# A change to a kernel

A Trainium2 kernel in Tile for eight cores. Each change is traced through the code before it is run; then its result is given, and at the end why.

## The inputs

From the reference program:

~~~python
kernel_name = 'mk_sandwich_d1_jaxref_r8_140a74'
~~~

The reference program's inputs, by name, type and shape, before any split over the cores:

~~~text
L0_attn_x: bfloat16 [2, 1024, 128]
L0_attn_wq: bfloat16 [128, 1024]
L0_attn_wk_down: bfloat16 [128, 64]
L0_attn_wv_down: bfloat16 [128, 64]
L0_attn_wk_up: bfloat16 [32, 128]
L0_attn_wv_up: bfloat16 [32, 128]
L0_attn_wo: bfloat16 [1024, 128]
L0_ffn_gate_weight: bfloat16 [32, 128]
L0_ffn_gate_bias: bfloat16 [32]
L0_ffn_w_gate: bfloat16 [32, 128, 64]
L0_ffn_w_up: bfloat16 [32, 128, 64]
L0_ffn_w_down: bfloat16 [32, 64, 128]
L0_ffn_shared_w_gate: bfloat16 [128, 64]
L0_ffn_shared_w_up: bfloat16 [128, 64]
L0_ffn_shared_w_down: bfloat16 [64, 128]
L0_ffn_anchor_w_gate: bfloat16 [16, 128, 32]
L0_ffn_anchor_w_up: bfloat16 [16, 128, 32]
L0_ffn_anchor_w_down: bfloat16 [16, 32, 128]
~~~

## The kernel

This version passes the check below.

~~~python
import re
from concourse import mybir
A = mybir.AluOpType
F = mybir.ActivationFunctionType
ENG = mybir.EngineType
BF = mybir.dt.bfloat16
F32 = mybir.dt.float32
I32 = mybir.dt.int32
U32 = mybir.dt.uint32
BIG = 3.0e38
NT = 1
LO, HI = 1.0e-25, 1.0e25
EPS = 1e-5
FILL = 0.6
SWITCH = {"full": 109, "row": 45, "col": 109, "c64": 109}
LNSET = "natural_log_exp_and_others"
SILUSET = "silu_and_others"
ORDER = """
40d 38d 24p 41d 22p 39d 25a 17d 26p 42d 28p 23a 18d 36p 27d 43a 29a 19d 30p 32p3 20d 44a 31d 45d 33a 34p 37a 68d 46p4 69d 70d 47a 51p 35a 67d 53p 21d
71d 48p2 52a 54d 72a 55p3 49d 50a 73a 56d 57p 74d 62p1 79d 58a 75p7 80d 76d 81d 77p 63a 82d 59d 87p 78d 83p 88a 60p 84d 61p 132p 64d 91a 85p 133a 96p
92g 136p 86d 65p 97d 89d 94p 98d 66p 137a 90p 100d 140p 99d 95d 93p1 141a 101p 144p 112d 102d 113d 103p1 114p 104d 145a 148p 115d 105p 116p 106d 134p
149a 117d 138p 121d 139p 153p 118d 135p 119d 120g 107p 154a 150d 157p 108d 122d 142p 126d 158a 123d 143p 125d 146p 124g 151p 155d 161a 152p 159d 147p
156p 128d 163a 109d 127d 160p 129g 162p 110d 130p6 164d 131d 165d 199g 184p 211p 111d 166p 185a 217p 213a 186d 167d 207p 200d 188d 168p 201p 208p 187g
169d 216p 209a 189d 170d 212p 190d 171d 173d 218a 224p3 172g 210d 214a 220p 174d 229p2 178d 226a 175d 225p 177d 176g 221p7 219d 231a 222a 215g 179d
227a 230p2 191d 180d 182p6 192d 183d 232d 181g 238p 223d 267p 239a 268p 269a 263p 240d 193d 258p 242d 270a 241g 281p 194d 262p 228g 243d 195d 257p2
265a 244d 196d 245d 197d 282p7 260a 246d 198d 247d 202d 271g 248d 264a 203p 273p 249d 250d 204d 278p 259a 251d 266d 205p3 252d 206a 261d 272p 275a
234g 285p 233d 253p 277p1 254a 237d 274a 286p 235d 255p3 283a 236d 276g 256a 287p5 284d 279a 291d 288p 293d 302a 296p 289p 292d 294g 290p 280d 297p
298p 303d 299p 295d 300p 304d 301p 307d 305a 309d 306a 310d 308d 311a 313d 312a 314d
"""
class Plan:
    def __init__(self):
        self.ops = []
        self.keys = []
    def readers_of(self, i, key):
        n = 0
        for r, w in self.keys[i + 1:]:
            n += key in r
            if key in w:
                break
        return n
    def op(self, eng, cost, fn, r=(), w=(), after=0, boost=0, cfg="full"):
        self.ops.append((eng if isinstance(eng, dict) else {eng: cost}, fn))
        self.keys.append((r, w))
def input_shard_spec():
    return {"L0_attn_x": ("core_a", None, None)}
def kernel(tc, ins, outs):
    nc = tc.nc
    out = outs[0]
    V, S, G, T = nc.vector, nc.scalar, nc.gpsimd, nc.tensor
    p = {k.replace("L0_attn_", "").replace("L0_ffn_", ""): v for k, v in ins.items()}
    with tc.sbuf_pool(name="c", bufs=1) as cp, tc.psum_pool(name="ps", bufs=1) as pp:
        made = {}
        def ct(shape, dt, name):
            if name not in made:
                made[name] = cp.tile(shape, dt, name=name)
            return made[name]
        nbank = [0]
        def bank(b, shape, dt, name):
            nbank[0] += 1
            return pp.tile(shape, dt, name=f"{name}{nbank[0]}", offset=2048 * b)
        S.preload_act_table_set(LNSET)
        x = [ct([128, 4, 128], BF, f"x{h}") for h in range(2)]
        xsrc = p["x"][0].rearrange("(k p) f -> p k f", p=128)
        pidt = ct([128, 1], U32, "pidt")
        wq = [ct([128, 4, 128], BF, f"wq{a}") for a in range(2)]
        wkd = ct([128, 64], BF, "wkd")
        wvd = ct([128, 64], BF, "wvd")
        wku = ct([32, 128], BF, "wku")
        wvu = ct([32, 128], BF, "wvu")
        wo = ct([128, 8, 128], BF, "wo")
        gwn = ct([32, 128], BF, "gwn")
        biasb = ct([128, 32], BF, "biasb")
        nc.sync.dma_start(out=x[0][:], in_=xsrc[:, 0:4, :])
        wqv = p["wq"].rearrange("f (a h d) -> a f h d", a=2, h=4)
        nc.sync.dma_start(out=wq[0][:], in_=wqv[0])
        nc.sync.dma_start(out=wq[1][:], in_=wqv[1])
        nc.sync.dma_start(out=pidt[:], in_=nc.partition_id_tensor[:].to_broadcast([128, 1]))
        nc.sync.dma_start(out=wku[:], in_=p["wk_up"][:, :])
        nc.sync.dma_start(out=wkd[:], in_=p["wk_down"][:, :])
        nc.sync.dma_start(out=x[1][:], in_=xsrc[:, 4:8, :])
        nc.sync.dma_start(out=wvd[:], in_=p["wv_down"][:, :])
        nc.sync.dma_start(out=wvu[:], in_=p["wv_up"][:, :])
        nc.sync.dma_start(out=wo[:], in_=p["wo"].rearrange("(h d) o -> d h o", h=8))
        nc.sync.dma_start(out=gwn[:], in_=p["gate_weight"][:, :])
        nc.sync.dma_start(out=biasb[:], in_=p["gate_bias"][:].unsqueeze(0).to_broadcast([128, 32]))
        gw = ct([128, 2688], BF, "gw")
        uw = ct([128, 2688], BF, "uw")
        wd = ct([128, 21, 128], BF, "wd")
        G.memset(gw[:, 2624:2688], 0.0)
        G.memset(uw[:, 2624:2688], 0.0)
        G.memset(wd[64:128, 20, :], 0.0)
        for t, nm in ((gw, "gate"), (uw, "up")):
            nc.sync.dma_start(out=t[:, 0:2048].rearrange("f (e i) -> f e i", e=32), in_=p["w_" + nm].rearrange("e h i -> h e i"))
        for t, nm in ((gw, "gate"), (uw, "up")):
            nc.sync.dma_start(out=t[:, 2048:2560].rearrange("f (e i) -> f e i", e=16), in_=p["anchor_w_" + nm].rearrange("e h i -> h e i"))
            nc.sync.dma_start(out=t[:, 2560:2624], in_=p["shared_w_" + nm][:, :])
        nc.sync.dma_start(out=wd[:, 0:16, :], in_=p["w_down"].rearrange("e i h -> (e i) h").rearrange("(q c) h -> q c h", c=16))
        nc.sync.dma_start(out=wd[:, 16:20, :], in_=p["anchor_w_down"].rearrange("e i h -> (e i) h").rearrange("(q c) h -> q c h", c=4))
        nc.sync.dma_start(out=wd[0:64, 20, :], in_=p["shared_w_down"][:, :])
        def chunk_cols(w_, c):
            if c < 16:
                return w_[:, 0:2048].rearrange("f (q c) -> f q c", c=16)[:, :, c]
            if c < 20:
                return w_[:, 2048:2560].rearrange("f (q c) -> f q c", c=4)[:, :, c - 16]
            return w_[:, 2560:2688]
        P = Plan()
        op = P.op
        ident = ct([128, 128], BF, "ident")
        zt = ct([128, 128], BF, "zt")
        cen = ct([128, 128], BF, "cen")
        dio = ct([128, 32], F32, "dio")
        mhalf = ct([128, 1], F32, "mhalf")
        epst = ct([128, 1], F32, "epst")
        vv = [ct([128, 4, 2, 34], BF, f"vv{h}") for h in range(2)]
        pdiag = [ct([128, 8, 128], BF, f"pdiag{d}") for d in range(4)]
        gs = [ct([128, 2, 8], F32, f"gs{t}") for t in range(2)]
        ones = ct([128, 1], F32, "ones")
        V.memset(ones[:], 1.0)
        V.memset(zt[:], 0.0)
        V.memset(ident[:], 0.0)
        V.memset(epst[:], EPS)
        V.memset(cen[:], -1.0 / 128)
        V.memset(mhalf[:], -0.5)
        for d in range(1, 4):
            V.memset(pdiag[d][:, :, 0:32 * d], 0.0)
        G.iota(dio[:], pattern=[[-4, 32]], base=0, channel_multiplier=1, allow_small_or_imprecise_dtypes=True)
        G.affine_select(out=ident[:], in_=ident[:], compare_op=A.not_equal, fill=1.0, base=0, pattern=[[-1, 128]], channel_multiplier=1)
        G.affine_select(out=cen[:], in_=cen[:], compare_op=A.not_equal, fill=127.0 / 128, base=0, pattern=[[-1, 128]], channel_multiplier=1)
        for h in range(2):
            G.memset(vv[h][:, :, :, 32:33], 1.0)
            G.memset(gs[h][:, :, 4:8], -BIG)
        spread = [[ct([128, 128], BF, f"spread{k}{a}") for a in range(2)] for k in range(NT)]
        part = ct([128, 128], BF, "part")
        def band(t, first, width, value):
            G.memset(t[:], value)
            G.affine_select(out=t[:], in_=t[:], compare_op=A.is_ge, fill=0.0, base=width * first, pattern=[[1, 128]], channel_multiplier=-width)
            G.affine_select(out=t[:], in_=t[:], compare_op=A.is_ge, fill=0.0, base=width - 1 - width * first, pattern=[[-1, 128]], channel_multiplier=width)
        for k in range(NT):
            band(spread[k][0], 64 * k, 4, 1.0)
            band(spread[k][1], 64 * k + 32, 8, 0.1)
            band(part, 64 * k + 48, 8, 0.1)
            G.tensor_tensor(spread[k][1][:], spread[k][1][:], part[:], A.add)
        def load(name, t):
            op("dma", 1, lambda: None, w=[name], after=t)
        for t in range(2):
            V.memset(ct([128, 2, 64], BF, f"cwm{t}")[:], 0.0)
        load("pid", 3650)
        load("ident", 1650)
        load("cen", 1900)
        load("x0", 2870)
        load("wq0", 3250)
        load("wq1", 3650)
        load("wku", 3950)
        load("wkd", 4250)
        load("x1", 5050)
        load("wvd", 4850)
        load("wvu", 5000)
        load("wo", 6500)
        load("gwn", 6600)
        load("biasb", 6700)
        load("gw", 14000)
        load("uw", 15000)
        load("wd", 17200)
        ji = ct([128, 1], U32, "ji")
        jf = ct([128, 1], F32, "jf")
        sel = ct([128, 32], BF, "sel")
        msk = ct([128, 32], BF, "msk")
        cap = ct([128, 32], BF, "cap")
        op("dve", 70, lambda: V.tensor_single_scalar(ji[:], pidt[:], 3, A.bitwise_and), ["pid"], ["ji"])
        op("dve", 70, lambda: V.tensor_copy(jf[:], ji[:]), ["ji"], ["jf"])
        op("dve", 146, lambda: V.tensor_scalar(sel[:], dio[:], jf[:], None, A.is_equal), ["jf"], ["sel"])
        op("dve", 146, lambda: V.tensor_scalar(cap[:], dio[:], jf[:], None, A.is_le), ["jf"], ["cap"])
        op("dve", 146, lambda: V.tensor_scalar(msk[:], dio[:], jf[:], -1.0e30, A.is_gt, A.mult), ["jf"], ["msk"])
        def evac(dst, src, cost_dve, cost_act, r, w, only=None):
            ch = {"dve": cost_dve, "act": cost_act}
            if only:
                ch = {only: ch[only]}
            box = []
            def fn(e):
                (V.tensor_copy if e == "dve" else S.copy)(dst(), src())
            fn.engine = True
            op(ch, 0, fn, r, w)
        tl = {}
        def alloc(key, b, shape, dt):
            tl[key] = bank(b, shape, dt, key)
            return tl[key]
        wqT = [ct([128, 2, 128], BF, f"wqT{a}") for a in range(4)]
        upk = ct([128, 32], BF, "upk")
        upv = ct([128, 32], BF, "upv")
        wkc = ct([128, 64], BF, "wkc")
        wvc = ct([128, 64], BF, "wvc")
        wqk = ct([128, 4, 64], BF, "wqk")
        wvo = ct([128, 2, 128], BF, "wvo")
        gwT = ct([128, 32], BF, "gwT")
        def mm_wqT(a):
            ps = alloc(f"wqT{a}", a, [128, 2, 128], F32)
            for h in range(2):
                T.matmul(ps[:, h, :], lhsT=wq[a // 2][:, 2 * (a % 2) + h, :], rhs=cen[:], start=True, stop=True)
        for a in range(4):
            op("pe", 215, lambda a=a: mm_wqT(a), [f"wq{a // 2}", "cen"], [f"b{a}"])
            evac(lambda a=a: wqT[a][:], lambda a=a: tl[f"wqT{a}"][:], 331, 264, [f"b{a}"], [f"wqT{a}"])
        def turn(key, b, src, n):
            ps = alloc(key, b, [128, n], BF)
            T.transpose(ps[:], src[:], ident[0:n, 0:n])
        op("pe", 27, lambda: turn("upk", 7, wku, 32), ["wku", "ident"], ["b7"], cfg="row")
        evac(lambda: upk[:], lambda: tl["upk"][:], 81, 100, ["b7"], ["upk"])
        def mm_cen(key, b, src):
            ps = alloc(key, b, [128, 64], F32)
            T.matmul(ps[:], lhsT=cen[:], rhs=src[:], start=True, stop=True)
        op("pe", 60, lambda: mm_cen("wkc", 4, wkd), ["wkd", "cen"], ["b4"])
        evac(lambda: wkc[:], lambda: tl["wkc"][:], 130, 120, ["b4"], ["wkc"])
        def mm_wqk():
            ps = alloc("wqk", 7, [128, 4, 2, 32], F32)
            for h in range(8):
                T.matmul(ps[:, h % 4, h // 4, :], lhsT=wqT[h // 2][:, h % 2, :], rhs=upk[:], start=True, stop=True)
        op("pe", 195, mm_wqk, ["wqT0", "wqT1", "wqT2", "wqT3", "upk"], ["b7"])
        def wqk_out(e):
            dst, src = wqk[:].rearrange("f a b -> f (a b)"), tl["wqk"][:].rearrange("f a b c -> f (a b c)")
            if e == "dve":
                V.tensor_scalar(dst, src, 128.0 ** -0.5, None, A.mult)
            else:
                S.activation(dst, src, F.Copy, scale=128.0 ** -0.5)
        wqk_out.engine = True
        op({"dve": 331, "act": 264}, 0, wqk_out, ["b7"], ["wqk"])
        xT = [ct([128, 512], BF, f"xT{h}") for h in range(2)]
        kT = [ct([128, 256], BF, f"kT{h}") for h in range(2)]
        rstd = [ct([128, 4], F32, f"rstd{h}") for h in range(2)]
        selr = [ct([128, 4, 32], BF, f"selr{h}") for h in range(2)]
        qx = [ct([128, 128], BF, f"qx{h}") for h in range(2)]
        qlat = [ct([128, 4, 128], BF, "qlat1")] * 2
        qlatp = [ct([128, 2, 128], BF, f"qlat0{a}") for a in range(2)]
        def qlat_of(t, r, h0, n, q0):
            if t == 1:
                return qlat[1][r, h0:h0 + n, q0:128]
            return qlatp[h0 // 2][r, h0 % 2:h0 % 2 + n, q0:128]
        xc = [ct([128, 128], F32, f"xc{h}") for h in range(2)]
        xve = [ct([128, 1], F32, f"xve{h}") for h in range(2)]
        xmv = [ct([128, 2], F32, f"xmv{h}") for h in range(2)]
        xs6 = [ct([128, 6], F32, f"xs6{h}") for h in range(2)]
        mv4 = [ct([128, 4, 2], F32, f"mv4{h}") for h in range(2)]
        st4 = [ct([128, 4, 6], F32, f"st4{h}") for h in range(2)]
        lnv = [ct([128, 4], F32, f"lnv{h}") for h in range(2)]
        def mm_xT(h, b):
            ps = alloc(f"xT{h}", b, [128, 512], BF)
            for k in range(4):
                T.transpose(ps[:, 128 * k:128 * k + 128], (x[0] if h == 0 else xh)[:, k, :], ident[:])
        def mm_qx(h, b):
            ps = alloc(f"qx{h}", b, [128, 128], F32)
            for k in range(4):
                T.matmul(ps[:, 32 * k:32 * k + 32], lhsT=x[h][:, k, :], rhs=selr[h][:, k, :], start=True, stop=True)
        def mm_ql(h, b):
            ps = [alloc(f"ql{h}", b, [128, 4, 128], F32)] * 2
            if h == 0:
                ps[1] = alloc("qlx", 7, [128, 4, 128], F32)
            for i in range(4):
                for k in range(2):
                    T.matmul(ps[i // 2][64 * k:64 * k + 64, i, :], lhsT=wqk[:, i, :], rhs=qx[h][:], start=True, stop=True, tile_position=(0, 64 * k))
        def mm_kT(h, b):
            ps = alloc(f"kT{h}", b, [128, 256], F32)
            for k in range(2):
                T.matmul(ps[64 * k:64 * k + 64, :], lhsT=wkc[:], rhs=xT[h][:, 256 * k:256 * k + 256], start=True, stop=True, tile_position=(0, 64 * k))
        def mm_v(h, b):
            ps = alloc(f"v{h}", b, [128, 4, 64], F32)
            for k in range(4):
                T.matmul(ps[:, k, :], lhsT=xT[h][:, 128 * k:128 * k + 128], rhs=wvc[:], start=True, stop=True)
        def v_scale(h):
            V.tensor_tensor(vv[h][:, :, :, 0:32], tl[f"v{h}"][:].rearrange("p k (a l) -> p k a l", a=2), rstd[h][:].unsqueeze(2).unsqueeze(3).to_broadcast([128, 4, 2, 32]), A.mult)
        def mm_xr(h, b):
            ps = alloc(f"xr{h}", b, [128, 128], F32)
            for k in range(4):
                T.matmul(ps[32 * k:32 * k + 32, :], lhsT=sel[:], rhs=x[h][:, k, :], start=True, stop=True, tile_position=(0, 32 * k))
        def aggr(h):
            for k in range(4):
                V.bn_aggr(out=mv4[h][:, k, :], in_=st4[h][:, k, :])
        xh = ct([128, 4, 128], BF, "xh")
        def x_side(h, bx, bq, bl, bk, bv):
            def turn_x():
                op("pe", 430 if h == 0 else 264, lambda: mm_xT(h, bx), [f"x{h}" if h == 0 else "xh", "ident"], [f"b{bx}"])
                evac(lambda: xT[h][:], lambda: tl[f"xT{h}"][:], 331, 478, [f"b{bx}"], [f"xT{h}"], only="dve" if h else None)
            def norm_x(k):
                op("dve", 163, lambda: V.tensor_scalar(xh[:, k, :], x[1][:, k, :], rstd[1][:, k:k + 1], None, A.mult), ["x1", "rstd1"], [f"xh{k}", "xh"])
            if h == 0:
                turn_x()
            for k in range(4):
                op("dve", 202, lambda k=k: V.bn_stats(out=st4[h][:, k, :], in_=x[h][:, k, :]), [f"x{h}"], [f"st4{h}{k}"])
            op("dve", 300, lambda: aggr(h), [f"st4{h}{k}" for k in range(4)], [f"mv4{h}"])
            op("act", 190, lambda: S.activation(lnv[h][:], mv4[h][:, :, 1], F.Ln, bias=epst[:]), [f"mv4{h}", "TAB"], [f"lnv{h}"])
            op("act", 97, lambda: S.activation(rstd[h][:], lnv[h][:], F.Exp, scale=-0.5), [f"lnv{h}", "TAB"], [f"rstd{h}"])
            op("dve", 202, lambda: V.tensor_tensor(selr[h][:], sel[:].unsqueeze(1).to_broadcast([128, 4, 32]), rstd[h][:].unsqueeze(2).to_broadcast([128, 4, 32]), A.mult), ["sel", f"rstd{h}"], [f"selr{h}"])
            op("pe", 95, lambda: mm_qx(h, bq), [f"x{h}", f"selr{h}"], [f"b{bq}"])
            evac(lambda: qx[h][:], lambda: tl[f"qx{h}"][:], 198, 158, [f"b{bq}"], [f"qx{h}"])
            op("pe", 230, lambda: mm_ql(h, bl), ["wqk", f"qx{h}"], [f"b{bl}"] + ([] if h else ["b7"]), cfg="c64")
            if h:
                evac(lambda: qlat[h][:], lambda: tl[f"ql{h}"][:], 598, 478, [f"b{bl}"], [f"qlat{h}"], only="dve")
            else:
                for a in range(2):
                    evac(lambda a=a: qlatp[a][:], lambda a=a: tl["qlx" if a else "ql0"][:, 2 * a:2 * a + 2, :], 331, 264, ["b7" if a else f"b{bl}"], [f"qlat0{a}"])
            if h == 1:
                for k in range(4):
                    norm_x(k)
                turn_x()
            op("pe", 95 if h == 0 else 131, lambda: mm_kT(h, bk), ["wkc", f"xT{h}"], [f"b{bk}"], cfg="c64")
            evac(lambda: kT[h][:], lambda: tl[f"kT{h}"][:], 331, 264, [f"b{bk}"], [f"kT{h}"], only="dve" if h else None)
        def v_side(h, bv):
            op("pe", 135, lambda: mm_v(h, bv), [f"xT{h}", "wvc"], [f"b{bv}"])
            if h == 0:
                op("dve", 335, lambda: v_scale(h), [f"b{bv}", f"rstd{h}"], ["vv00", "vv01"])
            else:
                op("dve", 331, lambda: V.tensor_copy(vv[1][:, :, :, 0:32], tl["v1"][:].rearrange("p k (a l) -> p k a l", a=2)), [f"b{bv}"], ["vv10", "vv11"])
        open6 = [0]
        def fill(n):
            if open6[0]:
                return
            warm = bank(6, [128, 128], F32, "warm")
            for _ in range(n):
                T.matmul(warm[:], lhsT=zt[:], rhs=zt[:], start=True, stop=True)
        FILLS = (1, 1, 0, 0, 2, 2, 2, 2, 1, 0, 0, 0)
        steps = [(0, k) for k in range(4)] + [(1, k) for k in range(8)]
        pr = {}
        for t, kb in steps:
            pr[t, kb] = pdiag[kb - 4 * t] if kb >= 4 * t else ct([128, 8, 128], BF, f"pr{t}{kb}")
        def PE_MASK(t, d):
            return t == 1 and d == 3
        def dims(t, kb):
            d = kb - 4 * t
            q0 = max(0, 32 * d)
            return d, q0, 128 - q0
        first_col = {(t, 4 * t + 3): 256 for t in range(2)}
        def score(t, kb, b):
            d, q0, w = dims(t, kb)
            c0 = first_col.get((t, kb), 0)
            if c0:
                ps = tl[f"s{t}{kb}"] = tl[f"s{t}{kb - 1}"]
            else:
                ps = alloc(f"s{t}{kb}", b, [128, 2, 512], F32)
            sv = ps[:, :, c0:c0 + 4 * w].rearrange("p a (h q) -> p a h q", h=4)
            for kv in range(2):
                r = 64 * (kb % 4 // 2) + 32 * kv
                r = slice(r, r + 32)
                c = 128 * (kb % 2)
                n = 4 if t else 2
                for h0 in range(0, 4, n):
                    T.matmul(sv[:, kv, h0:h0 + n, :], lhsT=kT[kb // 4][r, c:c + 128], rhs=qlat_of(t, r, h0, n, q0), start=h0 == 0, stop=not (d >= 0 and PE_MASK(t, d)), skip_group_check=d >= 0)
            if d >= 0 and PE_MASK(t, d):
                for kv in range(2):
                    T.matmul(sv[:, kv, :, 0:32], lhsT=ident[:], rhs=msk[:].unsqueeze(1).to_broadcast([128, 4, 32]), start=False, stop=True, skip_group_check=True)
        def expo(t, kb):
            d, q0, w = dims(t, kb)
            c0 = first_col.get((t, kb), 0)
            ps = tl[f"s{t}{kb}"]
            dst = pr[t, kb][:].rearrange("p (a h) q -> p a h q", a=2)
            sc = rstd[0][:, kb:kb + 1] if kb < 4 else 1.0
            if w == 128:
                S.activation(dst.rearrange("p a h q -> p a (h q)"), ps[:], F.Exp, scale=sc)
            else:
                S.activation(dst[:, :, :, q0:128], ps[:, :, c0:c0 + 4 * w].rearrange("p a (h q) -> p a h q", a=2, h=4), F.Exp, scale=sc)
        def mask(t, kb, e):
            d, q0, w = dims(t, kb)
            p_ = pr[t, kb]
            (V if e == "dve" else G).tensor_tensor(p_[:, :, q0:q0 + 32], p_[:, :, q0:q0 + 32], cap[:].unsqueeze(1).to_broadcast([128, 8, 32]), A.mult)
        def mix(t, kb):
            if kb == 0:
                alloc(f"acc{t}", 4, [128, 8, 33], F32)
            for h in range(8):
                T.matmul(tl[f"acc{t}"][:, h, :], lhsT=pr[t, kb][:, h, :], rhs=vv[kb // 4][:, kb % 4, h // 4, 0:33],
                         start=kb == 0 and h == 0, stop=kb == 4 * t + 3, skip_group_check=True)
        def attend(i):
            t, kb = steps[i]
            d, q0, w = dims(t, kb)
            b = (0, 2, 0, 0, 2, 0, 2, 0, 2, 0, 2, 2)[i]
            pm = d >= 0 and PE_MASK(t, d)
            prk = f"pd{d}" if d >= 0 else f"pr{t}{kb}"
            if d == 2:
                pm2 = PE_MASK(t, 3)
                op("pe", 2.05 * 96 + (200 if pm2 else 0), lambda: (score(t, kb, b), score(t, kb + 1, b)), [f"kT{kb // 4}"] + (["qlat1"] if t else ["qlat00", "qlat01"]) + (["msk", "ident"] if pm2 else []), [f"b{b}", f"b{b + 1}"], cfg="row>full" if pm2 else "row")
            elif d != 3:
                op("pe", 2.05 * w, lambda: score(t, kb, b), [f"kT{kb // 4}"] + (["qlat1"] if t else ["qlat00", "qlat01"]), [f"b{b}", f"b{b + 1}"], cfg="row")
            op("act", (144 if kb < 4 else 51) + 6.67 * w, lambda: expo(t, kb), [f"b{b}", f"b{b + 1}", "rstd0", "TAB"], [prk])
            if d >= 0 and not pm:
                def fn(e):
                    mask(t, kb, e)
                fn.engine = True
                op({"pool": 625, "dve": 202}, 0, fn, [prk, "cap"], [prk])
            op("pe", 205, lambda: mix(t, kb), [prk, f"vv{kb // 4}0", f"vv{kb // 4}1", f"fl{i - 2}"] + (["b4"] if kb else []), ["b4", f"mix{i}"])
            n = FILLS[i]
            if n:
                op("pe", 66 * n, lambda: fill(n), [f"mix{i}"], [f"fl{i}"])
        def stats(t, nm, src, key, bankkey, act=False):
            s6 = ct([128, 6], F32, f"s6{nm}{t}")
            mv = ct([128, 2], F32, f"mv{nm}{t}")
            ve = ct([128, 1], F32, f"ve{nm}{t}")
            r = ct([128, 1], F32, f"r{nm}{t}")
            op("dve", 200, lambda: V.bn_stats(out=s6[:], in_=src()), [bankkey], [f"s6{nm}{t}"])
            op("dve", 75, lambda: V.bn_aggr(out=mv[:], in_=s6[:]), [f"s6{nm}{t}"], [f"mv{nm}{t}"])
            if act:
                op("act", 190, lambda: S.activation(ve[:], mv[:, 1:2], F.Ln, bias=epst[:]), [f"mv{nm}{t}", "TAB3"], [f"ve{nm}{t}"])
                op("act", 97, lambda: S.activation(r[:], ve[:], F.Exp, scale=-0.5), [f"ve{nm}{t}", "TAB3"], [f"r{nm}{t}"])
                return mv, r
            op("dve", 70, lambda: V.tensor_scalar(ve[:], mv[:, 1:2], EPS, None, A.add), [f"mv{nm}{t}"], [f"ve{nm}{t}"])
            op("pool", 505, lambda: G.tensor_tensor(r[:], ve[:], mhalf[:], A.pow), [f"ve{nm}{t}"], [f"r{nm}{t}"])
            return mv, r
        xnT = [ct([128, 128], BF, f"xnT{t}") for t in range(2)]
        x1c = [ct([128, 128], F32, f"x1c{t}") for t in range(2)]
        rec = ct([128, 2, 8], F32, "rec")
        def chain(t, guarded=False):
            yn = ct([128, 8, 32], BF, f"yn{t}")
            yT = ct([128, 2, 128], BF, f"yT{t}")
            x1 = ct([128, 128], F32, f"x1{t}")
            mr = ct([128, 1], F32, f"mr{t}")
            xn = ct([128, 128], BF, f"xn{t}")
            a = f"acc{t}"
            if not guarded:
                op("dve", 115, lambda: V.reciprocal(rec[:, t, :], tl[a][:, :, 32]), ["b4"], [f"rec{t}"])
                op("dve", 335, lambda: V.tensor_tensor(yn[:], tl[a][:, :, 0:32], rec[:, t, :].unsqueeze(2).to_broadcast([128, 8, 32]), A.mult), ["b4", f"rec{t}"], [f"yn{t}"])
            def mm_yT():
                ps = alloc(f"yT{t}", 7, [128, 2, 128], BF)
                for kv in range(2):
                    T.transpose(ps[:, kv, :], yn[:, 4 * kv:4 * kv + 4, :].rearrange("q h l -> q (h l)"), ident[:])
            op("pe", 130, mm_yT, [f"yn{t}"], ["b7"])
            evac(lambda: yT[:], lambda: tl[f"yT{t}"][:], 198, 260, ["b7"], [f"yT{t}"])
            def mm_at():
                ps = alloc(f"at{t}", 7, [128, 128], F32)
                for kv in range(2):
                    T.matmul(ps[:], lhsT=yT[:, kv, :], rhs=wvo[:, kv, :], start=kv == 0, stop=kv == 1)
            op("pe", 130, mm_at, [f"yT{t}", "wvo"], ["b7"])
            mv, r = stats(t, "a", lambda: tl[f"at{t}"][:], f"at{t}", "b7")
            cov, c2, va, vb, r2 = (ct([128, 1], F32, f"{s_}{t}") for s_ in ("cov", "c2", "va", "vb", "rb"))
            junk = ct([128, 128], F32, f"junk{t}")
            op("dve", 202, lambda: V.scalar_tensor_tensor(junk[:], tl[f"at{t}"][:], 2.0 / 128, xc[t][:], A.mult, A.mult, accum_out=cov[:]), ["b7", f"xc{t}"], [f"cov{t}"])
            op("dve", 130, lambda: V.scalar_tensor_tensor(va[:], mv[:, 1:2], r[:], cov[:], A.mult, A.add), [f"mva{t}", f"ra{t}", f"cov{t}"], [f"va{t}"])
            op("dve", 130, lambda: V.scalar_tensor_tensor(vb[:], va[:], r[:], xve[t][:], A.mult, A.add), [f"va{t}", f"ra{t}", f"xve{t}"], [f"vb{t}"])
            op("pool", 505, lambda: G.tensor_tensor(r2[:], vb[:], mhalf[:], A.pow), [f"vb{t}"], [f"rb{t}"])
            op("dve", 263, lambda: V.scalar_tensor_tensor(x1[:], tl[f"at{t}"][:], r[:], xc[t][:], A.mult, A.add), ["b7", f"ra{t}", f"xc{t}"], [f"x1{t}"])
            op("dve", 70, lambda: V.tensor_tensor(mr[:], mv[:, 0:1], r[:], A.mult), [f"mva{t}", f"ra{t}"], [f"mr{t}"])
            op("dve", 256, lambda: V.tensor_scalar(xn[:], x1[:], mr[:], r2[:], A.subtract, A.mult), [f"x1{t}", f"mr{t}", f"rb{t}"], [f"xn{t}"])
            op("dve", 70, lambda: V.tensor_tensor(c2[:], xmv[t][:, 0:1], mr[:], A.subtract), [f"mr{t}", f"xmv{t}"], [f"c2{t}"])
            op("pool", 574, lambda: G.tensor_scalar(x1c[t][:], x1[:], c2[:], None, A.add), [f"x1{t}", f"c2{t}"], [f"x1c{t}"])
            def mm_xn():
                ps = alloc(f"xnT{t}", 7, [128, 128], BF)
                T.transpose(ps[:], xn[:], ident[:])
            op("pe", 70, mm_xn, [f"xn{t}"], ["b7"])
            evac(lambda: xnT[t][:], lambda: tl[f"xnT{t}"][:], 131, 158, ["b7"], [f"xnT{t}"])
        cwb = [ct([128, 2, 128], BF, f"cwb{t}") for t in range(2)]
        def route(ts, rb, between=None):
            rk = f"b{rb}"
            m = len(ts)
            t0 = "".join(map(str, ts))
            def n(s):
                return f"{s}{t0}"
            th, s2, sc, sc2, wsel = (ct([128, m, 32], F32, n(s)) for s in ("th", "s2", "sc", "sc2", "wsel"))
            top = ct([128, m, 4, 8], F32, n("top"))
            g8, t8 = ct([128, m, 8], F32, n("g8")), ct([128, m, 8], F32, n("t8"))
            lt = ct([128, m, 4], F32, n("lt"))
            wsum, wsc, rw = (ct([128, m], F32, n(s)) for s in ("wsum", "wsc", "rw"))
            cwT = ct([128, 128], BF, n("cwT"))
            cwm = ct([128, 2, 64], BF, n("cwm"))
            lgk = n("lg")
            def mm_lg():
                ps = alloc(lgk, rb, [128, m, 32], F32)
                for k, t in enumerate(ts):
                    T.matmul(ps[:, k, :], lhsT=xnT[t][:], rhs=gwT[:], start=True, stop=True)
            def mm_T():
                ps = alloc(n("cT"), rb, [128, 128], BF)
                T.transpose(ps[:], cwm[:].rearrange("p a b -> p (a b)"), ident[:])
            def mm_cb():
                ps = alloc(n("cb"), rb, [128, m, 2, 128], F32)
                for k in range(m):
                    for a in range(2):
                        T.matmul(ps[:, k, a, :], lhsT=spread[k][a][:], rhs=cwT[:], start=True, stop=True)
            def bias():
                return biasb[:].unsqueeze(1).to_broadcast([128, m, 32])
            def per_token(ap, w_):
                return ap.to_broadcast([128, m, w_])
            def tops():
                for k in range(m):
                    for g in range(4):
                        V.max(out=top[:, k, g, :], in_=sc[:, k, 8 * g:8 * g + 8])
            def max_g8():
                for k in range(m):
                    V.max(out=g8[:, k, :], in_=gs[ts[0]][:, k, :])
            def max_t8():
                for k in range(m):
                    V.max(out=t8[:, k, :], in_=sc2[:, k, :])
            def weights():
                for k in range(m):
                    V.scalar_tensor_tensor(wsel[:, k, :], sc2[:, k, :], t8[:, k, 5:6], s2[:, k, :], A.is_ge, A.mult, accum_out=wsum[:, k:k + 1])
            gst = gs[ts[0]]
            w1 = 70 + 32 * m
            op("pe", 25 + 25 * m, mm_lg, [f"xnT{t}" for t in ts] + ["gwT"], [rk])
            op("act", 50 + 27 * m, lambda: S.activation(th[:], tl[lgk][:], F.Tanh, scale=0.5), [rk, "TAB2"], [n("th")])
            op("dve", w1, lambda: V.scalar_tensor_tensor(sc[:], th[:], 0.5, bias(), A.mult, A.add), [n("th"), "biasb"], [n("sc")])
            op("pool", 100 + 77 * m, lambda: G.tensor_scalar(s2[:], th[:], 0.5, 0.5, A.mult, A.add), [n("th")], [n("s2")])
            op("dve", 308 * m, tops, [n("sc")], [n("top")])
            op("dve", 68 + 4 * m, lambda: V.tensor_tensor(gst[:, 0:m, 0:4], top[:, :, :, 0], top[:, :, :, 1], A.add), [n("top")], [n("gs")])
            op("dve", 77 * m, max_g8, [n("gs")], [n("g8")])
            op("dve", 68 + 4 * m, lambda: V.tensor_tensor(lt[:], gst[:, 0:m, 0:4], per_token(g8[:, :, 1:2], 4), A.is_lt), [n("g8")], [n("lt")])
            op("dve", w1, lambda: V.scalar_tensor_tensor(sc2[:].rearrange("p m (g e) -> p (m g) e", g=4), lt[:].rearrange("p m g -> p (m g)").unsqueeze(2).to_broadcast([128, 4 * m, 8]), -BIG, sc[:].rearrange("p m (g e) -> p (m g) e", g=4), A.mult, A.add), [n("lt"), n("sc")], [n("sc2")])
            op("dve", 102 * m, max_t8, [n("sc2")], [n("t8")])
            op("dve", 163 * m, weights, [n("t8"), n("sc2"), n("s2")], [n("wsel"), n("wsum")])
            op("dve", w1, lambda: V.tensor_tensor(cwm[:, 0:m, 32:64].rearrange("p m (w l) -> p m l w", w=2), sc2[:].rearrange("p m (l w) -> p m l w", w=2), t8[:, :, 0:1].unsqueeze(3).to_broadcast([128, m, 16, 2]), A.is_ge), [n("t8"), n("sc2")], [n("cwm1")])
            op("dve", 70, lambda: V.tensor_scalar(wsc[:], wsum[:], 1e-20, 5.0, A.add, A.mult), [n("wsum")], [n("wsc")])
            op("dve", 75, lambda: V.reciprocal(rw[:], wsc[:]), [n("wsc")], [n("rw")])
            op("dve", w1, lambda: V.tensor_tensor(cwm[:, 0:m, 0:32], wsel[:], per_token(rw[:].unsqueeze(2), 32), A.mult), [n("wsel"), n("rw")], [n("cwm0")])
            if between:
                between()
            op("pe", 70, mm_T, [n("cwm0"), n("cwm1")], [rk])
            evac(lambda: cwT[:], lambda: tl[n("cT")][:], 131, 158, [rk], [n("cwT")])
            op("pe", 132 * m, mm_cb, [n("cwT")], [rk])
            for k, t in enumerate(ts):
                evac(lambda t=t: cwb[t][:], lambda k=k: tl[n("cb")][:, k, :, :], 331, 264, [rk], [f"cwb{t}"])
        def size(g):
            return (128, 4, 512) if g < 5 else (128, 1, 128)
        sg = {(t, g): ct([128, 512], BF, f"sg{t}{g}") for t in range(2) for g in range(6)}
        npair = [0]
        PAIRS = ((0, 1), (2, 3), (4, 5))
        def hidden(t, g, cast=False, cw_eng=("dve", "pool")):
            m, n, N = size(g)
            bg, bu = PAIRS[npair[0] % 3]
            npair[0] += 1
            a = sg[t, g][0:m, 0:N]
            key = f"sg{t}{g}"
            def mm(nm, b, w_):
                ps = alloc(f"{nm}{t}{g}", b, [128, 512], F32)
                for c in range(n):
                    T.matmul(ps[0:m, 128 * c:128 * c + 128], lhsT=chunk_cols(w_, 4 * g + c), rhs=xnT[t][:], start=True, stop=True)
            op("pe", 66 * n, lambda: mm("g", bg, gw), [f"xnT{t}", "gw"], [f"b{bg}"])
            op("pe", 66 * n, lambda: mm("u", bu, uw), [f"xnT{t}", "uw"], [f"b{bu}"])
            op("act", 40 + 0.86 * N, lambda: S.activation(a, tl[f"g{t}{g}"][0:m, 0:N], F.Silu), [f"b{bg}", "TAB2"], [key])
            if cast:
                u_ = ct([128, 512], BF, f"uc{t}{g}")
                op("act", 40 + 0.86 * N, lambda: S.copy(u_[0:m, 0:N], tl[f"u{t}{g}"][0:m, 0:N]), [f"b{bu}"], [f"uc{t}{g}"])
                def mul(e):
                    (V if e == "dve" else G).tensor_tensor(a, a, u_[0:m, 0:N], A.mult)
                mul.engine = True
                op({"dve": 0.52 * N + 70, "pool": 2.16 * N}, 0, mul, [key, f"uc{t}{g}"], [key])
            else:
                op("dve", 1.05 * N + 65, lambda: V.tensor_tensor(a, a, tl[f"u{t}{g}"][0:m, 0:N], A.mult), [key, f"b{bu}"], [key])
        def weigh(t, g, eng=None):
            key = f"sg{t}{g}"
            ch = {"dve": 335, "pool": 1107}
            if eng:
                ch = {eng: ch[eng]}
            def fn(e):
                a3 = sg[t, g][:].rearrange("p (c t) -> p c t", c=4)
                (V if e == "dve" else G).tensor_tensor(a3, a3, cwb[t][:, g // 4, :].unsqueeze(1).to_broadcast([128, 4, 128]), A.mult)
            fn.engine = True
            op(ch, 0, fn, [key, f"cwb{t}"], [key])
        def down(t, g, first, last, b):
            m, n, N = size(g)
            def fn():
                if first:
                    alloc(f"o{t}", b, [128, 128], F32)
                for c in range(n):
                    T.matmul(tl[f"o{t}"][:], lhsT=sg[t, g][0:m, 128 * c:128 * c + 128], rhs=wd[0:m, 4 * g + c, :],
                             start=first and c == 0, stop=last and c == n - 1)
            if t == 0 and first:
                P.last_fill = fn
            op("pe", 66 * n, fn, [f"sg{t}{g}", "wd"] + ([] if first else [f"b{b}"]), [f"b{b}"])
        res = [ct([128, 128], BF, f"res{t}") for t in range(2)]
        def fin(t, b, act):
            oc = ct([128, 128], F32, f"oc{t}")
            mv3, r3 = stats(t, "c", lambda: tl[f"o{t}"][:], f"o{t}", f"b{b}", act=act)
            op("dve", 256, lambda: V.tensor_scalar(oc[:], tl[f"o{t}"][:], mv3[:, 0:1], None, A.subtract), [f"b{b}", f"mvc{t}"], [f"oc{t}"])
            op("dve", 263, lambda: V.scalar_tensor_tensor(res[t][:], oc[:], r3[:], x1c[t][:], A.mult, A.add), [f"oc{t}", f"rc{t}", f"x1c{t}"], [f"res{t}"])
        x_side(0, 5, 4, 3, 2, 5)
        op("pe", 33, lambda: mm_cen("wvc", 4, wvd), ["wvd", "cen"], ["b4"])
        evac(lambda: wvc[:], lambda: tl["wvc"][:], 130, 120, ["b4"], ["wvc"])
        v_side(0, 5)
        attend(0)
        attend(1)
        x_side(1, 7, 5, 5, 7, 5)
        attend(2)
        attend(3)
        v_side(1, 7)
        def residual(h):
            op("pe", 70, lambda: mm_xr(h, 5), ["sel", f"x{h}"], ["b5"], cfg="col")
            op("dve", 200, lambda: V.bn_stats(out=xs6[h][:], in_=tl[f"xr{h}"][:]), ["b5"], [f"xs6{h}"])
            op("dve", 75, lambda: V.bn_aggr(out=xmv[h][:], in_=xs6[h][:]), [f"xs6{h}"], [f"xmv{h}"])
            op("dve", 258, lambda: V.tensor_scalar(xc[h][:], tl[f"xr{h}"][:], xmv[h][:, 0:1], None, A.subtract), ["b5", f"xmv{h}"], [f"xc{h}"])
            op("dve", 70, lambda: V.tensor_scalar(xve[h][:], xmv[h][:, 1:2], EPS, None, A.add), [f"xmv{h}"], [f"xve{h}"])
        residual(0)
        op("pe", 16, lambda: turn("upv", 7, wvu, 32), ["wvu", "ident"], ["b7"])
        evac(lambda: upv[:], lambda: tl["upv"][:], 81, 100, ["b7"], ["upv"], only="dve")
        def mm_wvo():
            ps = alloc("wvo", 5, [128, 2, 128], F32)
            for h in range(4):
                T.matmul(ps[32 * h:32 * h + 32, :, :], lhsT=upv[:], rhs=wo[:, h::4, :], start=True, stop=True, tile_position=(0, 32 * h))
        op("pe", 160, mm_wvo, ["upv", "wo"], ["b5"], cfg="col")
        evac(lambda: wvo[:], lambda: tl["wvo"][:], 331, 264, ["b5"], ["wvo"], only="dve")
        op("pe", 16, lambda: turn("gwT", 5, gwn, 32), ["gwn", "ident"], ["b5"])
        evac(lambda: gwT[:], lambda: tl["gwT"][:], 81, 100, ["b5"], ["gwT"], only="dve")
        residual(1)
        chain(0)
        for i in range(4, 12):
            attend(i)
        op("act", 1283, lambda: S.preload_act_table_set(SILUSET), [], ["TAB", "TAB2"])
        chain(1)
        recc = ct([128, 2, 8], F32, "recc")
        okj = ct([128, 2, 8], F32, "okj")
        okc = ct([128, 1], F32, "okc")
        oki = ct([1, 1], I32, "oki")
        def mm_ok():
            ps = alloc("ok", 6, [1, 1], F32)
            T.matmul(ps[:], lhsT=okc[:], rhs=ones[:], start=True, stop=True)
        def count_ok():
            op("pool", 225, lambda: G.tensor_scalar(recc[:], rec[:], LO, HI, A.max, A.min), ["rec0", "rec1"], ["recc"])
            op("dve", 102, lambda: V.scalar_tensor_tensor(okj[:], recc[:], 1.0, rec[:], A.mult, A.is_equal, accum_out=okc[:]), ["recc", "rec0", "rec1"], ["okc"])
            op("pe", 60, mm_ok, ["okc"], ["b6"])
            op("dve", 70, lambda: V.tensor_copy(oki[:], tl["ok"][:]), ["b6"], ["oki"])
        route((0,), 6, count_ok)
        CAST0 = (1, 4)
        CAST1 = (0, 1, 2, 3)
        for g in range(6):
            hidden(0, g, g in CAST0)
        for g in range(5):
            weigh(0, g)
        route((1,), 7)
        for g in range(6):
            hidden(1, g, g in CAST1)
        for i, g in enumerate((5, 0, 1, 2, 3, 4)):
            down(0, g, i == 0, i == 5, 6)
        for g in range(5):
            weigh(1, g)
        for i, g in enumerate((5, 0, 1, 2, 3, 4)):
            down(1, g, i == 0, i == 5, 7)
        op("act", 1283, lambda: S.preload_act_table_set(LNSET), [], ["TAB2", "TAB3"])
        fin(0, 6, True)
        fin(1, 7, True)
        with tc.manual_schedule(engines={ENG.PE, ENG.Activation, ENG.DVE, ENG.Pool}):
            fill(22)
            filling = True
            for m in re.finditer(r"(\d+)([padg])(\d*)", ORDER):
                i = int(m[1])
                fn = P.ops[i][1]
                e = {"p": "pe", "a": "act", "d": "dve", "g": "pool"}[m[2]]
                filling = filling and fn is not P.last_fill
                if "b6" in P.keys[i][0]:
                    open6[0] -= 1
                fn(e) if getattr(fn, "engine", False) else fn()
                if "b6" in P.keys[i][1]:
                    open6[0] = P.readers_of(i, "b6")
                if filling and m[3]:
                    fill(int(m[3]))
        def guarded_attention(t):
            K = 512 * (t + 1)
            past = ct([128, 1024], F32, "past")
            sm = ct([128, 1024], F32, "sm")
            pq = ct([128, 1024], BF, "pq")
            pT = ct([128, 1024], BF, "pT")
            nm = ct([128, 1], F32, "nm")
            rl = ct([128, 1], F32, "rl")
            yn = ct([128, 8, 32], BF, f"yn{t}")
            G.iota(past[:, 0:K], pattern=[[1, K]], base=-512 * t, channel_multiplier=-4, allow_small_or_imprecise_dtypes=True)
            V.tensor_scalar(past[:, 0:K], past[:, 0:K], jf[:], -1.0e30, A.is_gt, A.mult)
            for h in range(8):
                kv, i = h // 4, h % 4
                for c in range(2 * t + 2):
                    r = 64 * (c % 2) + 32 * kv
                    ps = bank(c, [128, 256], F32, "gs")
                    T.matmul(ps[:], lhsT=qlat_of(t, slice(r, r + 32), i, 1, 0)[:, 0, :], rhs=(kTn if c < 2 else kT[1])[r:r + 32, :], start=True, stop=True)
                    V.tensor_tensor(sm[:, 256 * c:256 * c + 256], ps[:], past[:, 256 * c:256 * c + 256], A.add)
                V.tensor_reduce(out=nm[:], in_=sm[:, 0:K], op=A.max, axis=mybir.AxisListType.X)
                V.tensor_scalar(nm[:], nm[:], -1.0, None, A.mult)
                S.activation(pq[:, 0:K], sm[:, 0:K], F.Exp, bias=nm[:])
                pst = bank(5, [128, 1024], BF, "gt")
                for kb in range(4 * t + 4):
                    T.transpose(pst[:, 128 * kb:128 * kb + 128], pq[:, 128 * kb:128 * kb + 128], ident[:])
                V.tensor_copy(pT[:, 0:K], pst[:, 0:K])
                pa = bank(4, [128, 33], F32, "ga")
                for kb in range(4 * t + 4):
                    T.matmul(pa[:], lhsT=pT[:, 128 * kb:128 * kb + 128], rhs=vv[kb // 4][:, kb % 4, kv, 0:33], start=kb == 0, stop=kb == 4 * t + 3)
                V.reciprocal(rl[:], pa[:, 32:33])
                V.tensor_scalar(yn[:, h, :], pa[:, 0:32], rl[:], None, A.mult)
        engines = [ENG.PE, ENG.Activation, ENG.DVE, ENG.Pool]
        good = nc.values_load(oki[0:1, 0:1], engines=engines, min_val=0, max_val=2048)
        every = [ct([128, 8, 128], BF, f"every{t}") for t in range(2)]
        outv = out.rearrange("b (t p j) f -> t p b j f", t=2, p=128, j=4)
        early = ct([128, 8, 2], BF, "early")
        with tc.collective(replica_groups=[list(range(8))], shared_outs=[every[0][:], every[1][:], early[:]], sems=3) as cc:
            pieces = ((early[:], zt[:, 0:2]), (every[0][:], res[0][:]), (every[1][:], res[1][:]))
            def send():
                return [cc.remote_dma_broadcast_einops(dst, src, remote_sem=sem, repeat="R p f -> S p R f") for (dst, src), sem in zip(pieces, cc.sems)]
            with tc.If(good < 2048) as branch:
                S.preload_act_table_set(LNSET)
                xf = ct([128, 4, 128], BF, "xf")
                kTn = ct([128, 256], BF, "kTn")
                for k in range(4):
                    V.tensor_scalar(xf[:, k, :], x[0][:, k, :], rstd[0][:, k:k + 1], None, A.mult)
                ps = bank(0, [128, 512], BF, "gx")
                for k in range(4):
                    T.transpose(ps[:, 128 * k:128 * k + 128], xf[:, k, :], ident[:])
                V.tensor_copy(xT[0][:], ps[:])
                mm_kT(0, 1)
                V.tensor_copy(kTn[:], tl["kT0"][:])
                guarded_attention(0)
                guarded_attention(1)
                S.preload_act_table_set(SILUSET)
                P = Plan()
                op = P.op
                for t in range(2):
                    chain(t, True)
                    route((t,), 6 + t)
                    for g in range(6):
                        hidden(t, g)
                    for g in range(5):
                        weigh(t, g, "dve")
                    for g in range(6):
                        down(t, g, g == 0, g == 5, 6 + t)
                    fin(t, 6 + t, False)
                for ch, fn in P.ops:
                    fn("dve" if "dve" in ch else "act") if getattr(fn, "engine", False) else fn()
                incs = send()
            with branch.Else():
                incs = send()
            cc.wait_inc(cc.sems[0], incs[0], acquire=[early[:]])
            for t in range(2):
                cc.wait_inc(cc.sems[t + 1], incs[t + 1], acquire=[every[t][:]])
                nc.sync.dma_start(out=outv[t], in_=every[t][:].rearrange("p (b j) f -> p b j f", b=2))
~~~

## The check

Each version is built for the chip and then run in the instruction-level simulator with its race detector on. The run must end, and the outputs must be finite and agree with the reference within bounds. A version can fail by a data race, a semaphore race, a deadlock, NaN or inf, wrong values, a read of memory that it has not written, or a refusal by the build. The simulator fills memory that was never written with NaN and refuses most reads of bytes that still belong to an earlier tile. Tile gives a tile its slot at its first write; tiles of one tag take their slots in the order in which the code first writes them, while other ready work may be reordered; a deadlock over slots is found when the kernel is built. The race detector takes semaphore waits and drains, with what follows from them, as order. Queue order serves between TensorE's matmuls and transposes, except in the row-tile case below; on another engine it does not order a compute instruction's write after an earlier compute instruction's read, whatever the distance. It also counts as data races, when nothing orders them, two engines on one PSUM bank and 32-partition quadrant, reads included; two matmuls from different row tiles of one tiling mode into one bank and quadrant; and two Pool instructions in which different Q7 cores both read or both write the same 16 partitions, the cores being counted from each operand's start partition. A wait on an engine's compute instruction covers its earlier compute instructions. Most reads of SBUF or PSUM bytes last written under another tensor's name are refused, padding included.

## Change 1, to the kernel above

~~~diff
--- before.py
+++ after.py
@@ -1,5 +1,6 @@
 import re
 from concourse import mybir
+from concourse.libnrt import PhysicalAddress, get_dma_mask_from_physical, logical_to_physical_core_id
 A = mybir.AluOpType
 F = mybir.ActivationFunctionType
 ENG = mybir.EngineType
@@ -675,11 +676,25 @@
         good = nc.values_load(oki[0:1, 0:1], engines=engines, min_val=0, max_val=2048)
         every = [ct([128, 8, 128], BF, f"every{t}") for t in range(2)]
         outv = out.rearrange("b (t p j) f -> t p b j f", t=2, p=128, j=4)
-        early = ct([128, 8, 2], BF, "early")
-        with tc.collective(replica_groups=[list(range(8))], shared_outs=[every[0][:], every[1][:], early[:]], sems=3) as cc:
-            pieces = ((early[:], zt[:, 0:2]), (every[0][:], res[0][:]), (every[1][:], res[1][:]))
+        with tc.collective(replica_groups=[list(range(8))], shared_outs=[every[0][:], every[1][:]], sems=2) as cc:
+            incs = {}
             def send():
-                return [cc.remote_dma_broadcast_einops(dst, src, remote_sem=sem, repeat="R p f -> S p R f") for (dst, src), sem in zip(pieces, cc.sems)]
+                for arm in tc.SwitchCoreId([ENG.Pool]):
+                    first = arm.logical - arm.logical % 8
+                    rank = arm.logical % 8
+                    incs.clear()
+                    for src in range(8):
+                        phys = [logical_to_physical_core_id(first % 128 + q, arm.node_id_4, trn_type="TRN2") for q in (src, 0)]
+                        mask = get_dma_mask_from_physical(*phys)
+                        for t in range(2):
+                            incs[t] = incs.get(t, 0) + bin(mask).count("1")
+                        if src == rank:
+                            pa = PhysicalAddress.from_phys(phys[1])
+                            for t in range(2):
+                                cc.remote_dma(every[t][:, src, :], res[t][:], remote_sem=cc.sems[t], pid=pa.pnc, routing_id=pa.rid, dma_engine_mask=mask)
+                    if rank == 0:
+                        for t in range(2):
+                            cc.wait_inc(cc.sems[t], incs[t], acquire=[every[t][:]])
             with tc.If(good < 2048) as branch:
                 S.preload_act_table_set(LNSET)
                 xf = ct([128, 4, 128], BF, "xf")
@@ -709,10 +724,8 @@
                     fin(t, 6 + t, False)
                 for ch, fn in P.ops:
                     fn("dve" if "dve" in ch else "act") if getattr(fn, "engine", False) else fn()
-                incs = send()
+                send()
             with branch.Else():
-                incs = send()
-            cc.wait_inc(cc.sems[0], incs[0], acquire=[early[:]])
+                send()
             for t in range(2):
-                cc.wait_inc(cc.sems[t + 1], incs[t + 1], acquire=[every[t][:]])
                 nc.sync.dma_start(out=outv[t], in_=every[t][:].rearrange("p (b j) f -> p b j f", b=2))
~~~

### Trace

1. The hunks in order.
   - Hunk 1 adds an import of `PhysicalAddress`, `get_dma_mask_from_physical` and `logical_to_physical_core_id`. It touches no buffer.
   - Hunk 2 drops the tile `early` ([128, 8, 2] BF), removes it from `shared_outs`, and takes `sems` from 3 to 2. It replaces `remote_dma_broadcast_einops` with a per-core switch on Pool, holding `cc.remote_dma` into `every[t][:, src, :]` and a `cc.wait_inc` under `if rank == 0`.
   - Hunk 3 turns `incs = send()` into `send()` in both branches. It drops the wait on `early` and the two per-`t` waits before the output DMAs, which remain.

2. The old exchange. Every core ran `remote_dma_broadcast_einops(dst, src, remote_sem=sem, repeat="R p f -> S p R f")` with destinations `every[0][:]` and `every[1][:]`. After it, every core ran `cc.wait_inc(cc.sems[t + 1], incs[t + 1], acquire=[every[t][:]])` and then `nc.sync.dma_start(out=outv[t], in_=every[t][:]...)`. All 8 cores therefore held all 8 slots before the store.

3. The removed block and its waits. `early` was filled from `zt[:, 0:2]`, waited on once, and never read by compute or stored. Does anything else use it or `cc.sems[0]` in its old meaning? The pieces list is gone, and the new code indexes `cc.sems[t]` for t in 0, 1, which fits `sems=2`. The SBUF use falls by 8 × 2 × 2 = 32 bytes per partition. No missing reader of `early` remains.

4. The core arms, with numbers. Take one group of eight with `arm.logical` = 0..7.
   - Arm 0: `first` = 0, `rank` = 0. The loop runs `src` = 0..7, and `phys` is the pair (core src, core 0). Only at `src == 0` does it issue two `remote_dma`, into `every[0][:, 0, :]` and `every[1][:, 0, :]`, addressed by `PhysicalAddress.from_phys(phys[1])`, which is core 0 itself.
   - Arm 3: `rank` = 3. At `src == 3` it issues two `remote_dma` into `every[t][:, 3, :]`, and the address is again that of `phys[1]`, core 0.
   - Arm 7: the same with slot 7, address core 0.

   The second member of the list is the literal 0 in `for q in (src, 0)`, so no arm ever addresses core 1 to 7.

5. Shapes of the new DMA. `every[t][:, src, :]` is [128, 128] BF and `res[t][:]` is [128, 128] BF. Dim 0 is the partition on both sides, nothing steps partitions in a later dim, and there is no cast. Slots 0..7 are disjoint, 128 × 2 = 256 bytes per partition each, so no two senders meet on core 0's bytes. The operands are legal on that count.

6. Is the semaphore count on core 0 consistent? `incs.clear()` runs at the start of each arm, so counts do not carry between arms. In arm 0, `incs[t]` sums `bin(mask).count("1")` over src = 0..7, with the same mask expression that each sender passes as `dma_engine_mask`. The Trainium skill (DMA: Bandwidth & Descriptors) has each participating engine's last descriptor add one after its own data lands, and only the full count means that everything landed. Arm 0 waits for the total of all eight senders on one semaphore, so a partial count cannot pass it. Whether `remote_dma` adds exactly one per mask bit depends on a builder method that is not printed, so the step makes no finding there.

7. Could different increments meet that wait wrongly? `cc.sems[0]` takes only the t = 0 messages and `cc.sems[1]` only the t = 1 messages. The wait asks for the sum over all sources, so no subset reaches it. On cores 1..7 no message arrives and no wait is issued, so nothing hangs there either. No cycle appears in the printed lines.

8. Is the store on core 0 ordered after the arrival? The wait sits in the Pool arm with `acquire=[every[t][:]]`, and the store is on sync after the branch. Tile makes semaphores from tile accesses, and the acquire names the whole tile that the store reads. Core 0's read then has a recorded predecessor. That holds on core 0 only.

9. `rec`, `res` and the guarded branch. `res[0]` and `res[1]` are written by `fin` in either branch before `send()`, under the same names, so the source of each message is written before it is read. `good` may differ between cores, since each counts its own `rec`. Both branches call the same `send()`, so a peer in the other branch still contributes its two messages. This closes.

10. What do cores 1..7 store? The last loop is outside the switch and unguarded: `nc.sync.dma_start(out=outv[t], in_=every[t][:].rearrange("p (b j) f -> p b j f", b=2))`. It runs on every core. Take core 3: who writes its `every[0]`?
    - Creation: `every = [ct([128, 8, 128], BF, f"every{t}") for t in range(2)]` writes nothing.
    - No `memset`, copy or local DMA in the printed code names `every`.
    - The only writes are the `remote_dma` of step 4, and all of them address core 0. Core 3's own slot 3 is not written locally either, because its own send goes to core 0 as well.

    So all 8 × 128 elements per partition of core 3's `every[0]` and `every[1]` are unwritten when the store reads them. The same holds for cores 1, 2, 4, 5, 6 and 7.

11. Could that read be harmless? The `if rank == 0` guard covers only the `wait_inc`, not the store. The bytes are filled with NaN by the simulator, and a read of unwritten memory counts as a failure in the check. Even if the read itself were let through, `out` on seven cores would be NaN. The only escape would be a check that looks at core 0 alone and tolerates the read, and nothing printed says so. The earlier broadcast gave all eight cores a full result.

12. Could it depend on timing? No. On seven cores no writer exists at any time, so every schedule meets the unwritten bytes at the `t = 0` store.

13. Weighing. The certain fault is the store of `every[t]` on cores 1..7, which no instruction anywhere fills. It is a read of never-written memory, and NaN in the output would be its consequence. Less certain are the increment count per mask bit and the builder's view of a wait inside one core arm, since their code is not printed. The forecast is a failure by a read of unwritten memory at the output DMAs on the cores other than 0.

Verdict before the run: it reads memory that it has not written, or goes out of bounds (chance of passing: 15 in 100).

### Result

The version read memory that it had not written, or went out of bounds.

~~~text
concourse.bass_interp.WorkerFailure: Worker process crashed during simulation: 4 (exit code 1), 5 (exit code 1), 6 (exit code 1), 8 (exit code 1)
Worker 4 raised RuntimeError: Attempt to read data for sbuf tensor every0_1067 (id: 186) accessed memory that's uninitialized
(The other workers' errors are in this exception's `raised`, and on stderr.)
~~~

## Why change 1 failed

Another version passed the same check. Against the failing version (the hunks that bear on the fault; one other is left out):

~~~diff
--- before.py
+++ after.py
@@ -141,6 +141,9 @@
             band(spread[k][1], 64 * k + 32, 8, 0.1)
             band(part, 64 * k + 48, 8, 0.1)
             G.tensor_tensor(spread[k][1][:], spread[k][1][:], part[:], A.add)
+        every = [ct([128, 8, 128], BF, f"every{t}") for t in range(2)]
+        for t in range(2):
+            G.memset(every[t][:], 0.0)
         def load(name, t):
             op("dma", 1, lambda: None, w=[name], after=t)
         for t in range(2):
@@ -674,7 +677,6 @@
                 V.tensor_scalar(yn[:, h, :], pa[:, 0:32], rl[:], None, A.mult)
         engines = [ENG.PE, ENG.Activation, ENG.DVE, ENG.Pool]
         good = nc.values_load(oki[0:1, 0:1], engines=engines, min_val=0, max_val=2048)
-        every = [ct([128, 8, 128], BF, f"every{t}") for t in range(2)]
         outv = out.rearrange("b (t p j) f -> t p b j f", t=2, p=128, j=4)
         with tc.collective(replica_groups=[list(range(8))], shared_outs=[every[0][:], every[1][:]], sems=2) as cc:
             incs = {}
~~~

On core r, `send()` pushes only to the core of `phys[1]`; `for q in (src, 0)` fixes that to core 0 of the group. So `every[t][:, src, :]` is filled on core 0 alone. The closing loop, `nc.sync.dma_start(out=outv[t], in_=every[t][:]...)`, runs on all eight cores. On seven no instruction and no peer writes `every0`. The store does wait there, but the join pads the arms without a `wait_inc` up to arm 0's total, so it proceeds and reads NaN-filled bytes; the message names `every0`. Workers 4, 5, 6 and 8 are listed; their mapping to cores is not printed.

The rule comes from the check: a version can fail by a read of memory that it has not written, as this store's read does.

`G.memset(every[t][:], 0.0)` in the first hunk printed, to which the creation is moved up from the line that the second removes, removes the error. It initializes the buffers; it delivers no result, so seven cores store zeros. Those zeros pass, so the check likely does not compare these outputs. On a chip, not run, the failing version's seven cores would likely store leftover SBUF bytes to `out` and core 0 would be right; that harms nothing that the check likely compares. The old version was protected by `remote_dma_broadcast_einops`, which filled `every` on every core.

The trace in hindsight. Steps 4 and 10 decided it: every send addresses core 0, yet the store is unguarded.

Step 7, "no wait is issued" on cores 1..7: the store after the join waits for arm 0's count, padded there. Its conclusion that nothing hangs stands.

Step 8, "The wait sits in the Pool arm" and "That holds on core 0 only": `wait_inc` executes nothing by default; the later store waits, on every core. The same corrects step 6's "Arm 0 waits for the total": the arm only announces that total, and the store waits for it.

Step 9, "written by `fin` in either branch": the Else arm holds only `send()`; its `res` comes from `fin` run before `tc.If`.

Step 6 left the count per mask bit open; the near version's pass settles it for the simulator. Step 11's doubt is likely settled: zeros on seven cores pass. Step 13 named no second fault.

To carry over. When a broadcast to all cores becomes a gather to one, check every later unguarded read of the receive buffer on the cores that no longer receive; a wait there can be met by padding without any data.
